# A change to a kernel

A Trainium2 kernel in raw Bass. Each change is traced through the code before it is run; then its result is given, and at the end why.

## The inputs

From the reference program:

~~~python
kernel_name = 'mk_gps_d2_gnn_r64_a6e6fc'
~~~

The reference program's inputs, by name, type and shape:

~~~text
x: float32 [1024, 512]
src: int32 [16384]
dst: int32 [16384]
edge_weight: float32 [16384]
L0_gnn_weight: float32 [512, 512]
L0_mix_ln1_g: float32 [2, 512]
L0_mix_ln1_b: float32 [2, 512]
L0_mix_ln2_g: float32 [2, 512]
L0_mix_ln2_b: float32 [2, 512]
L0_mix_Wq: float32 [2, 512, 512]
L0_mix_bq: float32 [2, 512]
L0_mix_Wk: float32 [2, 512, 512]
L0_mix_bk: float32 [2, 512]
L0_mix_Wv: float32 [2, 512, 512]
L0_mix_bv: float32 [2, 512]
L0_mix_Wo: float32 [2, 512, 512]
L0_mix_bo: float32 [2, 512]
L0_mix_proj: float32 [2, 256, 64]
L0_mix_W1: float32 [2, 512, 2048]
L0_mix_b1: float32 [2, 2048]
L0_mix_W2: float32 [2, 2048, 512]
L0_mix_b2: float32 [2, 512]
L0_ffn_wg: float32 [512, 8]
L0_ffn_bg: float32 [8]
L0_ffn_w1: float32 [8, 512, 1024]
L0_ffn_w3: float32 [8, 512, 1024]
L0_ffn_w2: float32 [8, 1024, 512]
L1_gnn_fc_w: float32 [512, 512]
L1_gnn_fc_b: float32 [512]
L1_gnn_w1_1: float32 [512, 512]
L1_gnn_w2_1: float32 [512, 512]
L1_gnn_b_1: float32 [512]
L1_gnn_w1_2: float32 [512, 512]
L1_gnn_w2_2: float32 [512, 512]
L1_gnn_b_2: float32 [512]
L1_mix_W_v: float32 [512, 512]
L1_mix_W_theta: float32 [512, 512]
L1_ffn_Wa: float32 [3, 160, 160]
L1_ffn_ba: float32 [3, 160]
L1_ffn_Ws: float32 [3, 160, 160]
L1_ffn_bs: float32 [3, 160]
~~~

## The kernel

This version passes the check below. Parts that the changes do not touch are left out, as marked.

~~~python
from contextlib import ExitStack
import math
import numpy as np
import concourse.bass as bass
from concourse import mybir
F32 = mybir.dt.float32
F32R = mybir.dt.float32r
I32 = mybir.dt.int32
U32 = mybir.dt.uint32
ALU = mybir.AluOpType
ACT = mybir.ActivationFunctionType
AX_X = mybir.AxisListType.X
P = 128
N = 1024
D = 512
NT = N // P
NK = D // P
HALF = 512
# ... lines 19 to 24 stand in the diff
MLP = 4
EXPERTS, EF = 8, 1024
FB = EF // D
VISITS = 15
CHUNKS = 23
PAIRS = 8
RING = 4
DEPTH = 2
# ... lines 33 to 37 left out
GE_LO = GE - P
# ... lines 39 to 42 left out
BLK = 2048
SLOTS = 3
# ... lines 45 to 51 left out
def weight_stream():
    order = []
# ... lines 54 to 60 left out
BLOCK_AT = {key: b for b, key in enumerate(STREAM)}
# ... lines 62 to 70 stand in the diff
            stages += [("kd" + s, 8, "AD"), ("qd" + s, 8, "D"), ("eT_a" + s, 4, "D"), ("ctx" + s, 1, "D"), ("csum" + s, 1, "A"),
                       ("o_a" + s, 4, "D"), ("eT_b" + s, 4, "D"), ("o_b" + s, 4, "D")]
        stages += [(f"o_T{l}", 8, "AD"), (f"wo{l}", 8, "D"), (f"y2_T{l}", 8, "AD")]
        for fb in range(MLP):
            stages += [(f"up{l}.{fb}", 8, "A"), (f"down{l}.{fb}", 8, "D")]
    stages += [("gnn", 8, "D"), ("xt_T", 8, "AD"), ("gate", 1, "D"), ("rank", 1, "D"), ("xT0", visit_tiles(0), "AD")]
# ... lines 77 to 80 left out
            stages.append((f"hT{v - 1}", 2 * visit_tiles(v - 1), "AD"))
        stages.append((f"u0.{v}", n, "D"))
        if v:
            stages.append((f"down_e{v - 1}", visit_tiles(v - 1), "A"))
        stages.append((f"g1.{v}", n, "A"))
        if v + 1 < VISITS:
            stages.append((f"xT{v + 1}", visit_tiles(v + 1), "AD"))
        stages.append((f"u1.{v}", n, "D"))
    stages += [(f"hT{VISITS - 1}", 2 * visit_tiles(VISITS - 1), "AD"), (f"down_e{VISITS - 1}", visit_tiles(VISITS - 1), "A")]
# ... lines 90 to 103 left out
    first, who, acts, dones = {}, [], [], []
    for name, count, engines in stages:
        first[name] = len(who)
# ... lines 107 to 111 left out
JOB, WHO, ACTS, DONES = job_plan()
# ... lines 113 to 117 left out
def gps_network(nc, a, out):
# ... lines 119 to 123 left out
    hg_dram = nc.dram_tensor("hg_dram", (N, D), F32, kind="Internal").ap()
    key_dram = nc.dram_tensor("key_dram", (NE,), F32, kind="Internal").ap()
    table_w = nc.dram_tensor("table_w", (TABLE + P, 1), F32, kind="Internal").ap()
    table_c = nc.dram_tensor("table_c", (TABLE + P, 1), F32, kind="Internal").ap()
    slots_x = nc.dram_tensor("slots_x", (CHUNKS * P, D), F32, kind="Internal").ap()
# ... lines 129 to 138 left out
        for fb in range(MLP):
# ... lines 140 to 158 left out
        for fb in range(MLP):
# ... lines 160 to 163 left out
        slot_order += [f"cnt{g}.{q}" for q in range(4)] + [f"gw1.{g}", f"gw2.{g}"]
# ... lines 165 to 171 stand in the diff
    raw_no, split_no, split_count = {}, {}, 0
    for i, b in enumerate(blocks):
        raw_no[b.name] = i
# ... lines 175 to 177 left out
    with ExitStack() as ctx:
        ctx.enter_context(nc.allow_non_contiguous_dma(reason="short parameter vectors laid out as columns"))
        def sem(name):
            return ctx.enter_context(nc.semaphore(name))
        top = [(nc.sbuf_base + 63) // 64 * 64]
        def region(nbytes):
            at = top[0]
            top[0] += (nbytes + 63) // 64 * 64
            assert top[0] <= nc.sbuf_usable_end, (top[0], nc.sbuf_usable_end)
            return at
        def place(name, shape, dtype=F32, at=None):
            size = 4
            for s in shape[1:]:
                size *= s
            return nc.alloc_sbuf_tensor_at(name, shape, dtype, offset=region(size) if at is None else at)
# ... lines 193 to 204 stand in the diff
        h_split = place("h_split", [P, 2, 2, 5, HALF], F32R, at_a + 4 * 12 * HALF)
        at_g = region(4 * NT * D)
# ... lines 207 to 231 stand in the diff
        proj_nat = place("proj_nat", [P, 2, 2, DH])
        proj = place("proj", [P, 2, NBF])
        rowv = place("rowv", [P, 3, D])
        colv = place("colv", [P, DEPTH, 40])
# ... lines 236 to 240 left out
        trash = place("trash", [P, 1])
# ... lines 242 to 251 left out
        wg_raw = place("wg_raw", [P, NK, EXPERTS])
        wg = place("wg", [P, 2, NK, EXPERTS], F32R)
        bg = place("bg", [P, EXPERTS])
# ... lines 255 to 300 left out
        y_T = place("y_T", [2 * GE_LO, N], F32, at_w + 4 * 2 * BLK)
# ... lines 302 to 311 left out
        job_full = sem("job_full")
        job_act = sem("job_act")
        job_done = sem("job_done")
        raw_full = [sem("raw_full0"), sem("raw_full1")]
        squared = sem("squared")
        hidden = sem("hidden")
        qexp_done = sem("qexp_done")
        hi_done = sem("hi_done")
        lo_done = sem("lo_done")
        scaled = sem("scaled")
# ... lines 322 to 327 stand in the diff
        var_ready = sem("var_ready")
        std_ready = sem("std_ready")
        ln_ready = sem("ln_ready")
# ... lines 331 to 333 left out
        hg_stored = sem("hg_stored")
        keys_ready = sem("keys_ready")
        trash_zeroed = sem("trash_zeroed")
# ... lines 337 to 343 stand in the diff
        proj_loaded = sem("proj_loaded")
# ... lines 345 to 351 left out
        slots_zeroed = sem("slots_zeroed")
# ... lines 353 to 374 left out
        ROWS = ["bv0", "bo0", "b20", "bv1", "bo1", "b21", "fc_b", "b_1", "b_2"]
# ... lines 376 to 389 left out
        def _(sp):
# ... lines 391 to 400 left out
            def load(r):
# ... lines 402 to 407 left out
                elif r >= 2 and blocks[r - 2].name in ("deg2", "deg3"):
                    sp.wait_ge(job_full, JOB["deg"] + 1)
                elif r >= 2:
                    free_raw(r)
                if b.name == "hg0":
                    sp.wait_ge(hg_stored, 16 * NT)
                if b.name == "adj0":
                    for s in added:
# ... lines 416 to 429 stand in the diff
                n, at = visit_tiles(v), visit_chunk(v) * P
                sp.dma_start(x_slot[:, v % 2, 0:n, :], slots_x[at:at + n * P, :].rearrange("(t p) d -> p t d", p=P))\
                    .then_inc(x_slot_loaded[v % 2], 16)
            sp.wait_ge(experts_ready, 1)
            for name in ("adj2", "adj3"):
                sp.wait_ge(lo_done, split_no[name] + 1)
            expert = {}
            for b, (v, which, fb) in enumerate(STREAM):
# ... lines 438 to 446 left out
                src = a["L0_ffn_" + which][bass.ds(expert[v], 1)]
                if which == "w2":
                    src = src[:, fb * D:(fb + 1) * D, :].rearrange("o (k p) n -> p (o k) n", p=P)
# ... lines 450 to 463 left out
        def _(pe):
            def bank(n):
                return PS[:, n % BANKS, :]
            def open_job(n):
                if n >= BANKS and "D" in WHO[n - BANKS]:
                    pe.wait_ge(job_done, DONES[n - BANKS])
                elif n >= BANKS:
                    pe.wait_ge(job_act, ACTS[n - BANKS])
# ... lines 472 to 483 left out
            def feature_job(n, act, s, m, c):
                open_job(n)
                for k in range(NK):
                    w = slice(k * D + m * P, k * D + m * P + P)
                    t = slice(k * N + c * HALF, k * N + c * HALF + HALF)
                    mm = split_mm(bank(n), W[:, s, 0, w], W[:, s, 1, w], act[:, 0, t], act[:, 1, t], k == 0, k == NK - 1)
                mm.then_inc(job_full, 1)
# ... lines 491 to 497 left out
            def token_job(n, act, s, t):
                open_job(n)
                token_mms(n, act, s, t).then_inc(job_full, 1)
            def table_job(n, act, s, half):
                open_job(n)
                for r in range(NT):
                    w = slice(r * 256 + half * P, r * 256 + half * P + P)
                    x = slice(r * D, (r + 1) * D)
                    mm = split_mm(bank(n), W[:, s, 0, w], W[:, s, 1, w], act[:, 0, x], act[:, 1, x], r == 0, r == NT - 1)
                mm.then_inc(job_full, 1)
# ... lines 508 to 521 left out
            def all_transposes(stage, src, ready, count):
                for c in range(2):
                    pe.wait_ge(ready, count + c)
                    for j in range(NK):
                        transpose_job(JOB[stage] + 4 * c + j, src, c, j)
            pe.wait_ge(consts, 1)
# ... lines 528 to 535 stand in the diff
            for q in range(3):
# ... lines 537 to 543 stand in the diff
                for i in range(2):
                    mm = pe.transpose(bank(n)[:, i * P:(i + 1) * P], proj_nat[:, i, :, :].rearrange("p a d -> p (a d)"), ident[:, :])
                mm.then_inc(job_full, 1)
                evacuated(f"y_T{l}", 8)
# ... lines 548 to 554 stand in the diff
                    for t in range(NT):
# ... lines 556 to 558 left out
                                           head_sel[:, :], start=True, stop=True)
# ... lines 560 to 566 stand in the diff
                for t in range(NT):
# ... lines 568 to 619 left out
                for c in range(2):
                    evacuated(f"o_b{l}.3", 4)
                    for j in range(NK):
                        transpose_job(JOB[f"o_T{l}"] + 4 * c + j, o_tok, c, j)
# ... lines 624 to 644 stand in the diff
            n = JOB["gate"]
# ... lines 646 to 859 left out
        def _(act):
            def bank(n):
                return PS[:, n % BANKS, :]
            def ask_row(name, after_job):
                if after_job is not None:
                    act.wait_ge(job_done, DONES[after_job])
                act.dma_start(rowv[:, row_at[name] % 3, :], row_src[name].partition_broadcast(P)).then_inc(row_loaded[row_at[name] % 3], 16)
            def split_hi(name):
# ... lines 868 to 873 stand in the diff
                act.activation(W[:, s % SLOTS, 0, :], raw[:, raw_no[name] % 2, :], ACT.Copy).then_inc(hi_done, 1)
# ... lines 875 to 878 left out
            def hi_transposed(stage, op, scale=1.0, bias=0.0):
                for c in range(2):
                    for j in range(NK):
                        n = JOB[stage] + 4 * c + j
                        act.wait_ge(job_full, n + 1)
                        dst = op[:, 0, j * N + c * HALF:j * N + (c + 1) * HALF]
                        if scale is None:
                            act.activation(dst, bank(n), ACT.Identity, scale=bias[0][:, j:j + 1], bias=bias[1][:, j:j + 1])\
                               .then_inc(job_act, 1)
                        else:
                            act.activation(dst, bank(n), ACT.Copy).then_inc(job_act, 1)
            def hi_slot(stage, name):
                s = slot_of[name]
                if s >= SLOTS:
                    act.wait_ge(job_full, slot_last_job[slot_order[s - SLOTS]] + 1)
                for k in range(NK):
                    n = JOB[stage] + k
# ... lines 896 to 925 stand in the diff
                act.activation(proj[DH:P, 1, :], bank(n)[DH:P, 0:NBF], ACT.Copy, scale=NORMALIZER).then_inc(job_act, 1)
                split_hi(f"wk{l}")
                for i, (x, dst) in enumerate((("q", q_T), ("k", k_T))):
                    for j in range(8):
# ... lines 930 to 932 left out
                        act.activation(dst[:, m, c * HALF:(c + 1) * HALF], bank(n), ACT.Identity,
                                       bias=colv[:, l, 8 + 4 * i + m:9 + 4 * i + m]).then_inc(job_act, 1)
# ... lines 935 to 944 left out
                for hp in range(HEADS // 2):
# ... lines 946 to 950 left out
                    def query_exp(t):
                        n = JOB["qd" + s] + t
                        act.wait_ge(job_done, DONES[n])
                        act.activation(G[:, t, :], G[:, t, :], ACT.Exp).then_inc(qexp_done, 1)
# ... lines 955 to 957 left out
                    for h in range(2):
                        act.activation(kd[:, h, :, :], kd[:, h, :, :], ACT.Exp, bias=nkmax[:, h:h + 1]).then_inc(kexp_done, 1)
                    for t in range(4, NT):
                        query_exp(t)
# ... lines 962 to 972 stand in the diff
                        m = fb * 4 + j // 2
                        act.wait_ge(job_full, n + 1)
                        act.activation(G[:, j, :], bank(n), ACT.Gelu, bias=colv[:, l, 24 + m:25 + m]).then_inc(job_act, 1)
# ... lines 976 to 989 left out
            LN1 = 4 * DEPTH + 3
# ... lines 991 to 997 stand in the diff
                split_hi(f"adj{q}")
# ... lines 999 to 1007 left out
            def released(b):
# ... lines 1009 to 1011 left out
                else:
                    stage = f"down_e{v}" if which == "w2" else f"{'g' if which == 'w1' else 'u'}{fb}.{v}"
# ... lines 1014 to 1128 left out
        def _(dve):
            def bank(n):
                return PS[:, n % BANKS, :]
            count = [0]
            def link(ins, loop=0):
                count[0] += 1
                ins.then_inc(dchain, 1)
                dve.wait_ge(dchain, count[0] + loop)
            def layer_norm(i, c, dst):
                for q in range(4):
                    ins = dve.bn_stats(stats[:, q, :], X[:, 4 * c + q, :])
                link(ins)
                for q in range(4):
                    ins = dve.bn_aggr(mv[:, 4 * c + q, :], stats[:, q, :])
                ins.then_inc(var_ready, 1)
                dve.wait_ge(std_ready, i)
                link(dve.reciprocal(rstd[:, 4 * c:4 * c + 4], sd[:, 4 * c:4 * c + 4]))
                for q in range(4):
                    t = 4 * c + q
                    ins = dve.tensor_scalar(dst[:, t, :], X[:, t, :], mv[:, t, 0:1], rstd[:, t:t + 1], ALU.subtract, ALU.mult)
                ins.then_inc(ln_ready, 1)
            def lo_transposed(stage, op, gb=None):
                for c in range(2):
                    for j in range(NK):
                        n = JOB[stage] + 4 * c + j
                        at = slice(j * N + c * HALF, j * N + (c + 1) * HALF)
                        if gb is not None:
                            dve.wait_ge(job_act, ACTS[n])
                            link(dve.tensor_scalar(tmp[:, j % 2, :], bank(n), gb[0][:, j:j + 1], gb[1][:, j:j + 1], ALU.mult, ALU.add))
                            dve.tensor_tensor(op[:, 1, at], tmp[:, j % 2, :], op[:, 0, at].bitcast(F32), ALU.subtract).then_inc(job_done, 1)
                        else:
                            dve.wait_ge(job_act, ACTS[n])
                            dve.tensor_tensor(op[:, 1, at], bank(n), op[:, 0, at].bitcast(F32), ALU.subtract).then_inc(job_done, 1)
            def lo_slot(stage, name):
                s = slot_of[name] % SLOTS
                for k in range(NK):
                    n = JOB[stage] + k
                    at = slice(k * D, (k + 1) * D)
                    dve.wait_ge(job_act, ACTS[n])
                    dve.tensor_tensor(W[:, s, 1, at], bank(n), W[:, s, 0, at].bitcast(F32), ALU.subtract).then_inc(job_done, 1)
# ... lines 1169 to 1190 stand in the diff
            for c in range(2):
# ... lines 1192 to 1197 stand in the diff
            link(ins)
            for i in range(2):
# ... lines 1200 to 1213 stand in the diff
                        at = src[:, j // 2, (j % 2) * HALF:(j % 2 + 1) * HALF]
                        dve.wait_ge(job_act, ACTS[n])
# ... lines 1216 to 1222 stand in the diff
                    if t == 0:
                        dve.wait_ge(job_act, ACTS[JOB[f"dk{l}"]])
# ... lines 1225 to 1228 left out
                for hp in range(HEADS // 2):
# ... lines 1230 to 1272 left out
                    dve.wait_ge(job_act, ACTS[JOB["csum" + s]])
                    for t in range(4):
                        normalise(t)
                    for t in range(4, NT):
# ... lines 1277 to 1283 stand in the diff
                    dve.wait_ge(job_full, n + 1)
                    link(dve.tensor_tensor(X[:, t, :], X[:, t, :], bank(n), ALU.add))
                    dve.tensor_tensor(X[:, t, :], X[:, t, :], rowv[:, row_at[f"bo{l}"] % 3, :], ALU.add).then_inc(job_done, 1)
# ... lines 1287 to 1303 stand in the diff
                        if fb + 1 < MLP:
                            dve.tensor_tensor(X[:, t, :], X[:, t, :], bank(n), ALU.add).then_inc(job_done, 1)
                        else:
                            row_wait(f"b2{l}")
                            link(dve.tensor_tensor(X[:, t, :], X[:, t, :], bank(n), ALU.add))
                            dve.tensor_tensor(X[:, t, :], X[:, t, :], rowv[:, row_at[f"b2{l}"] % 3, :], ALU.add).then_inc(job_done, 1)
# ... lines 1310 to 1317 stand in the diff
                raw_wait(dve, f"x{h}")
                dve.tensor_tensor(X[:, 4 * h:4 * h + 4, :].rearrange("p t n -> p (t n)"),
# ... lines 1320 to 1325 stand in the diff
                n = JOB["gnn"] + t
                dve.wait_ge(job_full, n + 1)
                dve.tensor_tensor(X[:, t, :], X[:, t, :], bank(n), ALU.add).then_inc(job_done, 1)
                if t % 4 == 3:
                    dve.wait_ge(job_done, DONES[n])
# ... lines 1331 to 1335 left out
            sc, ex1, ex2, oh1, oh2, wk = (g8[:, i, :, :] for i in (0, 2, 3, 4, 5, 1))
# ... lines 1337 to 1625 left out
        def _(pool):
            count = [0]
            def link(ins):
                count[0] += 1
                ins.then_inc(pchain, 1)
                pool.wait_ge(pchain, count[0])
            def lo(name):
                r = raw_no[name]
# ... lines 1634 to 1640 stand in the diff
                pool.tensor_tensor(lo_at, raw[:, r % 2, :], hi_at.bitcast(F32), ALU.subtract).then_inc(lo_done, 1)
            link(pool.memset(ident[:, :], 0.0))
            pool.affine_select(out=ident[:, :], in_=ident[:, :], compare_op=ALU.not_equal, fill=1.0, base=0,
                               pattern=[[-1, P]], channel_multiplier=1)
# ... lines 1645 to 1658 left out
            pool.affine_select(out=before_e[:, :, :], in_=ones[:, 0:(EXPERTS + 1) * EXPERTS].rearrange("p (j e) -> p j e", e=EXPERTS),
                               compare_op=ALU.is_gt, fill=0.0, base=0, pattern=[[1, EXPERTS + 1], [-1, EXPERTS]], channel_multiplier=0)
            pool.affine_select(out=upper[:, :], in_=ones[:, :], compare_op=ALU.is_gt, fill=0.0, base=0,
# ... lines 1662 to 1703 stand in the diff
                    c = scattered[0]
                    if c == EC:
# ... lines 1706 to 1751 stand in the diff
            for q in range(4):
                lo(f"adj{q}")
            pool.wait_ge(slots_ready, 1)
            for t in range(NT):
                for c in range(2):
                    pool.indirect_dma_start(out=slots_x, out_offset=bass.IndirectOffsetOnAxis(ap=slot_ix[:, c, t:t + 1].bitcast(U32), axis=0),
                                            in_=G[:, t, :], in_offset=None).then_inc(scattered_x, 16)
# ... lines 1759 to 1770 left out
            def gcn_scale(g, which):
                name = f"gw{which}.{g}"
                beta = float(np.log(1.0 / (g + 1) + 1.0))
                by = 0.1 if which == 2 else 1.0
                r = raw_no[name]
# ... lines 1776 to 1785 stand in the diff
            for tile in (w1_a, w1_r, w2_n):
# ... lines 1787 to 1821 left out
            def rest_split(layer, i):
# ... lines 1823 to 1825 left out
                pool.wait_ge(job_act, ACTS[n])
                if SPLITS[layer, i] > 1:
                    pool.wait_ge(h_split_pool, SPLITS[layer, i] - 1)
                link(pool.tensor_copy(both, full))
# ... lines 1830 to 1836 stand in the diff
    import concourse.bacc as _bacc
# ... lines 1838 to 1849 left out
~~~

## The check

Each version is built for the chip and then run in the instruction-level simulator with its race detector on. The run must end, and the outputs must be finite and agree with the reference within bounds. A version can fail by a data race, a semaphore race, a deadlock, NaN or inf, wrong values, a read of memory that it has not written, or a refusal by the build. The simulator fills memory that was never written with NaN and refuses most reads of bytes that still belong to an earlier tile. The race detector takes semaphore waits and drains, with what follows from them, as order. Queue order serves between TensorE's matmuls and transposes, except in the row-tile case below; on another engine it does not order a compute instruction's write after an earlier compute instruction's read, whatever the distance. It also counts as data races, when nothing orders them, two engines on one PSUM bank and 32-partition quadrant, reads included; two matmuls from different row tiles of one tiling mode into one bank and quadrant; and two Pool instructions in which different Q7 cores both read or both write the same 16 partitions, the cores being counted from each operand's start partition. A wait on an engine's compute instruction covers its earlier compute instructions. Most reads of SBUF or PSUM bytes last written under another tensor's name are refused, padding included.

## Change 1, to the kernel above

~~~diff
--- before.py
+++ after.py
@@ -19,6 +19,8 @@
 NE = 16384
 EC = NE // P
 EB = 4
+EG = 16
+EARLY_BATCHES = 8
 TABLE = N * N
 HEADS, DH, NBF = 8, 64, 256
 VW = DH + 1
@@ -62,9 +64,12 @@
 ON_DVE = [b < 3 or b % 3 == 0 for b in range(len(STREAM))]
 LO_COUNT = [sum(1 for c in range(b + 1) if ON_DVE[c] == ON_DVE[b]) for b in range(len(STREAM))]
 def job_plan():
-    stages = [("xn_T", 8, "AD"), ("gnn_w_T", 4, "AD"), ("hg", 8, "A"), ("edge_T", 1, "D")]
+    stages = [("xn_T", 8, "AD"), ("gnn_w_T", 4, "AD"), ("par_T", 1, "D"), ("hg", 4, "A"), ("y_T0", 8, "AD"), ("hg_late", 4, "A"),
+              ("edge_T", 1, "D")]
     for l in range(DEPTH):
-        stages += [(f"y_T{l}", 8, "AD"), (f"proj{l}", 1, "A"), (f"q{l}", 8, "A"), (f"dq{l}", 1, "A"), (f"k{l}", 8, "A"),
+        if l:
+            stages.append((f"y_T{l}", 8, "AD"))
+        stages += [(f"proj{l}", 1, "A"), (f"q{l}", 8, "A"), (f"dq{l}", 1, "A"), (f"k{l}", 8, "A"),
                    (f"dk{l}", 1, "A"), (f"v{l}", 8, "D"), (f"vsum{l}", 1, "A")]
         for hp in range(HEADS // 2):
             s = f"{l}.{hp}"
@@ -165,7 +170,7 @@
     slot_of = {name: i for i, name in enumerate(slot_order)}
     slot_last_job = {b.name: b.last_job for b in blocks}
     slot_last_job["kv"] = JOB["xkv"] + 7
-    slot_last_job["gnn_w"] = JOB["hg"] + 7
+    slot_last_job["gnn_w"] = JOB["hg_late"] + 3
     slot_last_job["l1_wv"] = JOB["xwv"] + 7
     slot_last_job["l1_wth"] = JOB["theta"] + 7
     slot_last_job["l1_fc"] = JOB["h"] + 7
@@ -193,12 +198,12 @@
         X = place("X", [P, NT, D])
         at_a = region(2 * 4 * 4096)
         op_a = place("op_a", [P, 2, 4096], F32R, at_a)
-        kd = place("kd", [P, 2, NT, NBF], F32, at_a)
-        o_tok = place("o_tok", [P, NT, D], F32, at_a + 4 * 4096)
         at_b = region(2 * 4 * 4096)
         op_b = place("op_b", [P, 2, 4096], F32R, at_b)
-        q_T = place("q_T", [P, NK, N], F32, at_b)
-        k_T = place("k_T", [P, NK, N], F32, at_b + 4 * 4096)
+        kd = place("kd", [P, 2, NT, NBF], F32, at_b)
+        o_tok = place("o_tok", [P, NT, D], F32, at_b + 4 * 4096)
+        q_T = place("q_T", [P, NK, N], F32, at_a)
+        k_T = place("k_T", [P, NK, N], F32, at_a + 4 * 4096)
         xwv = place("xwv", [P, NT, D], F32, at_b)
         theta = place("theta", [P, NT, D], F32, at_b + 4 * 4096)
         h_full = place("h_full", [P, 2, 2, 3, HALF], F32, at_a)
@@ -207,25 +212,28 @@
         G = place("G", [P, NT, D], F32, at_g)
         at_w = region(4 * SLOTS * 2 * BLK)
         W = place("W", [P, SLOTS, 2, BLK], F32R, at_w)
+        hg = place("hg", [P, NT, D], F32, at_w + 4 * 2 * 2 * BLK)
         raw = place("raw", [P, 2, BLK])
         at_v = region(4 * NT * HEADS * VW)
         V = place("V", [P, NT, HEADS, VW], F32, at_v)
         zero = place("zero", [P, 4096], F32, at_v)
-        key_row = place("key_row", [P, EB, P], F32, at_v)
-        w_row = place("w_row", [P, EB, P], F32, at_v + 2048)
-        same = place("same", [P, EB, P], F32, at_v + 4096)
-        picked = place("picked", [P, EB, P], F32, at_v + 6144)
-        edge_int = place("edge_int", [P, 2, P], I32, at_v + 8192)
-        edge_f = place("edge_f", [P, 5, P], F32, at_v + 10240)
+        key_row = place("key_row", [P, 2, EB, P], F32, at_v)
+        w_row = place("w_row", [P, 2, EB, P], F32, at_v + 4096)
+        picked = place("picked", [P, 2, EB, P], F32, at_v + 8192)
         at_e = region(4 * 4 * 4 * P)
         E_T = place("E_T", [P, 4, 4, P], F32, at_e)
         tmp = place("tmp", [P, 2, D], F32, at_e)
+        col_rows = place("col_rows", [2 * 40, P], F32, at_e)
+        edge_int = place("edge_int", [P, 2, P], I32, at_e + 4096)
+        edge_f = place("edge_f", [P, 5, P], F32, at_e + 5120)
         keycols = place("keycols", [P, 3, P])
         edge_ix = place("edge_ix", [P, 2, P], I32)
         edge_add = place("edge_add", [P, 2, P])
-        batch = place("batch", [P, 4, EB])
+        batch = place("batch", [P, 3, EG])
         ident = place("ident", [P, P])
-        lower = place("lower", [P, P])
+        at_o = region(4 * P)
+        order = place("order", [P, P], F32, at_o)
+        scaled_ident = place("scaled_ident", [P, P], F32, at_o)
         ones = place("ones", [P, P])
         eps_ones = place("eps_ones", [P, P])
         head_sel = place("head_sel", [P, 2])
@@ -322,6 +330,7 @@
         raw_added = sem("raw_added")
         x_loaded = sem("x_loaded")
         params_loaded = sem("params_loaded")
+        gate_loaded = sem("gate_loaded")
         nibble_loaded = sem("nibble_loaded")
         row_loaded = [sem(f"row_loaded{i}") for i in range(3)]
         consts = sem("consts")
@@ -337,7 +346,7 @@
         key_stored = sem("key_stored")
         edge_loaded = sem("edge_loaded")
         zeroed = sem("zeroed")
-        edge_row = sem("edge_row")
+        edge_row = [sem("edge_row0"), sem("edge_row1")]
         edge_row_free = sem("edge_row_free")
         edge_ready = sem("edge_ready")
         added = [sem("added_w"), sem("added_c")]
@@ -416,14 +425,33 @@
                         sp.wait_ge(s, 16 * EC)
                 n = b.source.shape[1]
                 sp.dma_start(raw[:, r % 2, :].rearrange("p (k n) -> p k n", k=n), b.source).then_inc(raw_full[r % 2], 16)
+            def edge_rows(b):
+                if b == 0:
+                    sp.wait_ge(zeroed, 64)
+                    sp.wait_ge(key_stored, 16)
+                if b == EARLY_BATCHES:
+                    sp.wait_ge(job_full, JOB["o_T0"])
+                if b >= 2:
+                    sp.wait_ge(edge_row_free, b - 1)
+                at = slice(b * EB * P, (b + 1) * EB * P)
+                sp.dma_start(key_row[:, b % 2, :, :].rearrange("p c j -> p (c j)"), key_dram[at].partition_broadcast(P))\
+                    .then_inc(edge_row[b % 2], 16)
+                sp.dma_start(w_row[:, b % 2, :, :].rearrange("p c j -> p (c j)"), a["edge_weight"][at].partition_broadcast(P))\
+                    .then_inc(edge_row[b % 2], 16)
             first_l1 = raw_no["deg0"]
             store_at = raw_no["gnn_w"] + 3
             for r in range(first_l1):
                 load(r)
                 if r == store_at:
                     for t in range(NT):
-                        sp.wait_ge(job_act, ACTS[JOB["hg"] + t])
-                        sp.dma_start(hg_dram[t * P:(t + 1) * P, :], G[:, t, :]).then_inc(hg_stored, 16)
+                        sp.wait_ge(job_act, ACTS[JOB["hg"] + t if t < 4 else JOB["hg_late"] + t - 4])
+                        sp.dma_start(hg_dram[t * P:(t + 1) * P, :], hg[:, t, :]).then_inc(hg_stored, 16)
+                    for b in range(EARLY_BATCHES):
+                        edge_rows(b)
+                for fb in range(MLP):
+                    if r == raw_no[f"down0.{fb}"] + 2:
+                        for b in range(EARLY_BATCHES + 6 * fb, EARLY_BATCHES + 6 * fb + 6):
+                            edge_rows(b)
             def load_x_slots(v):
                 if v >= 2:
                     sp.wait_ge(job_full, JOB[f"xT{v - 2}"] + visit_tiles(v - 2))
@@ -528,8 +556,15 @@
             all_transposes("xn_T", X, ln_ready, 1)
             weight_transpose("gnn_w_T", "gnn_w")
             evacuated("gnn_w_T", 4)
-            for t in range(NT):
+            n = JOB["par_T"]
+            pe.wait_ge(params_loaded, 16 * PARAMS_MIX)
+            open_job(n)
+            pe.transpose(bank(n)[:, 0:2 * 40], col_rows[:, :], ident[0:2 * 40, 0:2 * 40]).then_inc(job_full, 1)
+            for t in range(4):
                 token_job(JOB["hg"] + t, op_a, slot_of["gnn_w"] % SLOTS, t)
+            all_transposes("y_T0", G, ln_ready, 3)
+            for t in range(4, NT):
+                token_job(JOB["hg_late"] + t - 4, op_a, slot_of["gnn_w"] % SLOTS, t)
             pe.wait_ge(keys_ready, 1)
             n = JOB["edge_T"]
             open_job(n)
@@ -537,7 +572,8 @@
                 mm = pe.transpose(bank(n)[:, q * P:(q + 1) * P], edge_f[:, 2 + q, :], ident[:, :])
             mm.then_inc(job_full, 1)
             for l in range(DEPTH):
-                all_transposes(f"y_T{l}", G, ln_ready, 3 + 4 * l)
+                if l:
+                    all_transposes(f"y_T{l}", G, ln_ready, 3 + 4 * l)
                 n = JOB[f"proj{l}"]
                 pe.wait_ge(proj_loaded, 64 * (l + 1))
                 open_job(n)
@@ -548,7 +584,7 @@
                 for i, (x, w) in enumerate((("q", "wq"), ("k", "wk"))):
                     w_wait(f"{w}{l}")
                     for j in range(8):
-                        feature_job(JOB[f"{x}{l}"] + j, op_a, slot_of[f"{w}{l}"] % SLOTS, j // 2, j % 2)
+                        feature_job(JOB[f"{x}{l}"] + j, op_b, slot_of[f"{w}{l}"] % SLOTS, j // 2, j % 2)
                     n = JOB[f"d{x}{l}"]
                     pe.wait_ge(squared, 16 * l + 8 * i + 8)
                     open_job(n)
@@ -560,7 +596,7 @@
                     mm.then_inc(job_full, 1)
                 w_wait(f"wv{l}")
                 for t in range(NT):
-                    token_job(JOB[f"v{l}"] + t, op_a, slot_of[f"wv{l}"] % SLOTS, t)
+                    token_job(JOB[f"v{l}"] + t, op_b, slot_of[f"wv{l}"] % SLOTS, t)
                 n = JOB[f"vsum{l}"]
                 evacuated(f"v{l}", 8)
                 open_job(n)
@@ -624,21 +660,21 @@
                 evacuated(f"o_T{l}", 8)
                 w_wait(f"wo{l}")
                 for t in range(NT):
-                    token_job(JOB[f"wo{l}"] + t, op_b, slot_of[f"wo{l}"] % SLOTS, t)
+                    token_job(JOB[f"wo{l}"] + t, op_a, slot_of[f"wo{l}"] % SLOTS, t)
                 all_transposes(f"y2_T{l}", G, ln_ready, 5 + 4 * l)
                 evacuated(f"y2_T{l}", 8)
                 for fb in range(MLP):
                     w_wait(f"up{l}.{fb}")
                     for j in range(8):
-                        feature_job(JOB[f"up{l}.{fb}"] + j, op_a, slot_of[f"up{l}.{fb}"] % SLOTS, j // 2, j % 2)
+                        feature_job(JOB[f"up{l}.{fb}"] + j, op_b, slot_of[f"up{l}.{fb}"] % SLOTS, j // 2, j % 2)
                     w_wait(f"down{l}.{fb}")
                     pe.wait_ge(hidden, 8 * (MLP * l + fb) + 8)
                     for t in range(NT):
-                        token_job(JOB[f"down{l}.{fb}"] + t, op_b, slot_of[f"down{l}.{fb}"] % SLOTS, t)
+                        token_job(JOB[f"down{l}.{fb}"] + t, op_a, slot_of[f"down{l}.{fb}"] % SLOTS, t)
             pe.wait_ge(lo_done, split_no["hg1"] + 1)
             for t in range(NT):
                 w_wait(f"adj{t // 2}")
-                table_job(JOB["gnn"] + t, op_a, slot_of[f"adj{t // 2}"] % SLOTS, t % 2)
+                table_job(JOB["gnn"] + t, op_b, slot_of[f"adj{t // 2}"] % SLOTS, t % 2)
             all_transposes("xt_T", G, ln_ready, 4 * DEPTH + 3)
             evacuated("xt_T", 8)
             pe.wait_ge(wg_ready, 1)
@@ -868,6 +904,8 @@
                 s = slot_of[name]
                 if s >= SLOTS:
                     act.wait_ge(job_full, slot_last_job[slot_order[s - SLOTS]] + 1)
+                if name == "wk0":
+                    act.wait_ge(hg_stored, 16 * NT)
                 if name.startswith("gw"):
                     act.wait_ge(scaled, 2 * int(name[4]) + int(name[2]))
                 raw_wait(act, name)
@@ -896,30 +934,32 @@
                     act.wait_ge(job_full, n + 1)
                     act.activation(W[:, s % SLOTS, 0, k * D:(k + 1) * D], bank(n), ACT.Copy).then_inc(job_act, 1)
             for l in range(DEPTH):
-                at = 0
+                at = 40 * l
                 for name, cols in (("ln1_g", 4), ("ln1_b", 4), ("bq", 4), ("bk", 4), ("ln2_g", 4), ("ln2_b", 4), ("b1", 16)):
-                    act.dma_start(colv[:, l, at:at + cols], a["L0_mix_" + name][l].rearrange("(j p) -> p j", p=P))\
+                    act.dma_start(col_rows[at:at + cols, :], a["L0_mix_" + name][l].rearrange("(j p) -> j p", p=P))\
                         .then_inc(params_loaded, 16)
                     at += cols
-            act.dma_start(wg_raw[:, :, :], a["L0_ffn_wg"].rearrange("(k p) e -> p k e", p=P)).then_inc(params_loaded, 16)
-            act.dma_start(bg[:, :], a["L0_ffn_bg"].partition_broadcast(P)).then_inc(params_loaded, 16)
-            for i in range(3):
-                ask_row(ROWS[i], None)
-            act.wait_ge(params_loaded, 16 * PARAMS_MIX)
             act.wait_ge(consts, 1)
             for c in range(2):
                 ln_sqrt(1 + c, c)
             hi_transposed("xn_T", op_a)
             hi_slot("gnn_w_T", "gnn_w")
-            split_hi("wq0")
-            for t in range(NT):
-                n = JOB["hg"] + t
-                act.wait_ge(job_full, n + 1)
-                act.activation(G[:, t, :], bank(n), ACT.Copy).then_inc(job_act, 1)
+            for i in range(3):
+                ask_row(ROWS[i], None)
             for c in range(2):
                 ln_sqrt(3 + c, c)
+            def hg_out(stage, first):
+                for t in range(first, first + 4):
+                    n = JOB[stage] + t - first
+                    act.wait_ge(job_full, n + 1)
+                    act.activation(hg[:, t, :], bank(n), ACT.Copy).then_inc(job_act, 1)
+            hg_out("hg", 0)
+            act.wait_ge(job_done, DONES[JOB["par_T"]])
             for l in range(DEPTH):
-                hi_transposed(f"y_T{l}", op_a, None, (colv[:, l, 0:4], colv[:, l, 4:8]))
+                hi_transposed(f"y_T{l}", op_b, None, (colv[:, l, 0:4], colv[:, l, 4:8]))
+                if l == 0:
+                    split_hi("wq0")
+                    hg_out("hg_late", 4)
                 n = JOB[f"proj{l}"]
                 act.wait_ge(job_full, n + 1)
                 act.activation(proj[0:DH, 0, :], bank(n)[0:DH, 0:NBF], ACT.Copy, scale=NORMALIZER)
@@ -962,11 +1002,11 @@
                     n = JOB["csum" + s]
                     act.wait_ge(job_full, n + 1)
                     act.activation(csum[:, :, :].rearrange("p h d -> p (h d)"), bank(n)[:, 0:2 * VW], ACT.Copy).then_inc(job_act, 1)
-                hi_transposed(f"o_T{l}", op_b)
+                hi_transposed(f"o_T{l}", op_a)
                 split_hi(f"down{l}.0")
                 ln_sqrt(5 + 4 * l, 0)
                 ln_sqrt(6 + 4 * l, 1)
-                hi_transposed(f"y2_T{l}", op_a, None, (colv[:, l, 16:20], colv[:, l, 20:24]))
+                hi_transposed(f"y2_T{l}", op_b, None, (colv[:, l, 16:20], colv[:, l, 20:24]))
                 for fb in range(MLP):
                     for j in range(8):
                         n = JOB[f"up{l}.{fb}"] + j
@@ -991,7 +1031,7 @@
             for h in range(2):
                 act.wait_ge(job_full, JOB["up1.3"] + 8)
                 raw_wait(act, f"hg{h}")
-                act.activation(op_a[:, 0, h * BLK:(h + 1) * BLK], raw[:, raw_no[f"hg{h}"] % 2, :], ACT.Copy).then_inc(hi_done, 1)
+                act.activation(op_b[:, 0, h * BLK:(h + 1) * BLK], raw[:, raw_no[f"hg{h}"] % 2, :], ACT.Copy).then_inc(hi_done, 1)
             for i in range(3):
                 ask_row(ROWS[6 + i], JOB["down1.3"] + 7)
             for q in range(3):
@@ -1169,22 +1209,26 @@
             def row_wait(name):
                 dve.wait_ge(row_loaded[row_at[name] % 3], 16 * (row_at[name] // 3 + 1))
             def edge_batch(b):
-                cs = slice(b * EB, (b + 1) * EB)
-                dve.wait_ge(edge_row, 32 * (b + 1))
-                link(dve.tensor_tensor(same[:, :, :], key_row[:, :, :], keycols[:, 0, cs].unsqueeze(2).to_broadcast([P, EB, P]),
-                                       ALU.is_equal))
-                link(dve.tensor_tensor(picked[:, :, :], same[:, :, :], w_row[:, :, :], ALU.mult))
-                dve.tensor_reduce(edge_add[:, 0, cs], picked[:, :, :], AX_X, ALU.add).then_inc(edge_row_free, 1)
-                link(dve.tensor_reduce(edge_add[:, 1, cs], same[:, :, :], AX_X, ALU.add))
-                link(dve.tensor_tensor(picked[:, :, :], same[:, :, :], lower[:, :].unsqueeze(1).to_broadcast([P, EB, P]), ALU.mult))
-                link(dve.tensor_reduce(batch[:, 0, :], picked[:, :, :], AX_X, ALU.add))
-                link(dve.tensor_scalar(batch[:, 1, :], batch[:, 0, :], 0.0, None, ALU.is_equal))
+                dve.wait_ge(edge_row[b % 2], 32 * (b // 2 + 1))
+                for q in range(EB):
+                    mine = keycols[:, 0, b * EB + q:b * EB + q + 1]
+                    dve.scalar_tensor_tensor(out=picked[:, 0, q, :], in0=key_row[:, b % 2, q, :], scalar=mine, in1=w_row[:, b % 2, q, :],
+                                             op0=ALU.is_equal, op1=ALU.mult)
+                    ins = dve.scalar_tensor_tensor(out=picked[:, 1, q, :], in0=key_row[:, b % 2, q, :], scalar=mine, in1=order[:, :],
+                                                   op0=ALU.is_equal, op1=ALU.mult)
+                ins.then_inc(edge_row_free, 1)
+                dve.wait_ge(edge_row_free, b + 1)
+                link(dve.tensor_reduce(edge_add[:, :, b * EB:(b + 1) * EB], picked[:, :, :, :], AX_X, ALU.add))
+                if b % (EG // EB) < EG // EB - 1:
+                    return
+                cs = slice((b + 1) * EB - EG, (b + 1) * EB)
+                link(dve.tensor_scalar(batch[:, 0, :], edge_add[:, 1, cs], 2.0 * P, None, ALU.is_lt))
                 for i in range(2):
-                    ins = dve.scalar_tensor_tensor(out=batch[:, 2 + i, :], in0=keycols[:, i, cs], scalar=trash[:, :],
-                                                   in1=batch[:, 1, :], op0=ALU.subtract, op1=ALU.mult)
+                    ins = dve.scalar_tensor_tensor(out=batch[:, 1 + i, :], in0=keycols[:, i, cs], scalar=trash[:, :],
+                                                   in1=batch[:, 0, :], op0=ALU.subtract, op1=ALU.mult)
                 link(ins)
                 for i in range(2):
-                    ins = dve.tensor_scalar(edge_ix[:, i, cs], batch[:, 2 + i, :], trash[:, :], None, ALU.add)
+                    ins = dve.tensor_scalar(edge_ix[:, i, cs], batch[:, 1 + i, :], trash[:, :], None, ALU.add)
                 ins.then_inc(edge_ready, 1)
             dve.wait_ge(consts, 1)
             dve.wait_ge(x_loaded, 16 * NT)
@@ -1192,6 +1236,11 @@
                 layer_norm(1 + c, c, X)
             lo_transposed("xn_T", op_a)
             lo_slot("gnn_w_T", "gnn_w")
+            n = JOB["par_T"]
+            dve.wait_ge(job_full, n + 1)
+            dve.tensor_copy(colv[:, :, :].rearrange("p l c -> p (l c)"), bank(n)[:, 0:2 * 40]).then_inc(job_done, 1)
+            for c in range(2):
+                layer_norm(3 + c, c, G)
             dve.wait_ge(edge_loaded, 16 * 3)
             for i in range(2):
                 ins = dve.tensor_copy(edge_f[:, i, :], edge_int[:, i, :])
@@ -1200,14 +1249,14 @@
                 ins = dve.scalar_tensor_tensor(out=edge_f[:, 2 + i, :], in0=edge_f[:, 1 - i, :], scalar=float(N),
                                                in1=edge_f[:, i, :], op0=ALU.mult, op1=ALU.add)
             ins.then_inc(keys_ready, 1)
-            n = JOB["edge_T"]
-            dve.wait_ge(job_full, n + 1)
-            dve.tensor_copy(keycols[:, :, :].rearrange("p a c -> p (a c)"), bank(n)[:, 0:3 * P]).then_inc(job_done, 1)
-            dve.wait_ge(hg_stored, 16 * NT)
-            for c in range(2):
-                layer_norm(3 + c, c, G)
+            dve.wait_ge(job_done, DONES[JOB["par_T"]])
             for l in range(DEPTH):
-                lo_transposed(f"y_T{l}", op_a, (colv[:, l, 0:4], colv[:, l, 4:8]))
+                lo_transposed(f"y_T{l}", op_b, (colv[:, l, 0:4], colv[:, l, 4:8]))
+                if l == 0:
+                    n = JOB["edge_T"]
+                    dve.wait_ge(job_full, n + 1)
+                    dve.tensor_copy(keycols[:, :, :].rearrange("p a c -> p (a c)"), bank(n)[:, 0:3 * P]).then_inc(job_done, 1)
+                    dve.wait_ge(job_done, DONES[n])
                 for i, (x, src) in enumerate((("q", q_T), ("k", k_T))):
                     for j in range(8):
                         n = JOB[f"{x}{l}"] + j
@@ -1216,7 +1265,11 @@
                         if i == 1 and j == 0:
                             dve.wait_ge(job_full, JOB[f"dq{l}"] + 1)
                         dve.tensor_tensor(G[:, j, :], at, at, ALU.mult).then_inc(squared, 1)
+                        if l == 0 and j % 2:
+                            edge_batch(4 * i + j // 2)
                 row_wait(f"bv{l}")
+                if l == 0:
+                    dve.wait_ge(key_stored, 16)
                 for t in range(NT):
                     n = JOB[f"v{l}"] + t
                     dve.wait_ge(job_full, n + 1)
@@ -1277,7 +1330,7 @@
                         e_t(t)
                     for t in range(4, NT):
                         normalise(t)
-                lo_transposed(f"o_T{l}", op_b)
+                lo_transposed(f"o_T{l}", op_a)
                 row_wait(f"bo{l}")
                 for t in range(NT):
                     n = JOB[f"wo{l}"] + t
@@ -1287,17 +1340,17 @@
                     if t % 4 == 3:
                         dve.wait_ge(job_done, DONES[n])
                         layer_norm(5 + 4 * l + t // 4, t // 4, G)
-                lo_transposed(f"y2_T{l}", op_a, (colv[:, l, 16:20], colv[:, l, 20:24]))
+                lo_transposed(f"y2_T{l}", op_b, (colv[:, l, 16:20], colv[:, l, 20:24]))
                 for fb in range(MLP):
                     for j in range(8):
                         n = JOB[f"up{l}.{fb}"] + j
                         m, c = j // 2, j % 2
                         at = slice(m * N + c * HALF, m * N + (c + 1) * HALF)
                         dve.wait_ge(job_act, ACTS[n])
-                        link(dve.tensor_copy(op_b[:, 0, at], G[:, j, :]))
-                        dve.tensor_tensor(op_b[:, 1, at], G[:, j, :], op_b[:, 0, at].bitcast(F32), ALU.subtract).then_inc(hidden, 1)
-                        if l == 0 and j % 2:
-                            edge_batch(8 * fb + j // 2)
+                        link(dve.tensor_copy(op_a[:, 0, at], G[:, j, :]))
+                        dve.tensor_tensor(op_a[:, 1, at], G[:, j, :], op_a[:, 0, at].bitcast(F32), ALU.subtract).then_inc(hidden, 1)
+                        if l == 0 and j % 2 and j < 7:
+                            edge_batch(EARLY_BATCHES + 6 * fb + j // 2)
                     for t in range(NT):
                         n = JOB[f"down{l}.{fb}"] + t
                         dve.wait_ge(job_full, n + 1)
@@ -1310,8 +1363,8 @@
                             if l + 1 < DEPTH and t % 4 == 3:
                                 dve.wait_ge(job_done, DONES[n])
                                 layer_norm(7 + 4 * l + t // 4, t // 4, G)
-                        if l == 0 and t % 2:
-                            edge_batch(8 * fb + 4 + t // 2)
+                        if l == 0 and t % 2 and t < 7:
+                            edge_batch(EARLY_BATCHES + 6 * fb + 3 + t // 2)
             LN1 = 4 * DEPTH + 3
             dve.wait_ge(job_done, DONES[JOB["down1.3"] + 7])
             for h in range(2):
@@ -1320,6 +1373,7 @@
                                   X[:, 4 * h:4 * h + 4, :].rearrange("p t n -> p (t n)"),
                                   raw[:, raw_no[f"x{h}"] % 2, :], ALU.add).then_inc(raw_added, 1)
             dve.wait_ge(raw_added, 2)
+            dve.wait_ge(gate_loaded, 32)
             link(dve.tensor_copy(wg[:, 0, :, :], wg_raw[:, :, :]))
             dve.tensor_tensor(wg[:, 1, :, :], wg_raw[:, :, :], wg[:, 0, :, :].bitcast(F32), ALU.subtract).then_inc(wg_ready, 1)
             for t in range(NT):
@@ -1634,7 +1688,7 @@
                 pool.wait_ge(hi_done, split_no[name] + 1)
                 if name.startswith("hg"):
                     h = int(name[2])
-                    hi_at, lo_at = (op_a[:, i, h * BLK:(h + 1) * BLK] for i in range(2))
+                    hi_at, lo_at = (op_b[:, i, h * BLK:(h + 1) * BLK] for i in range(2))
                 else:
                     s = slot_of[name] % SLOTS
                     hi_at, lo_at = W[:, s, 0, :], W[:, s, 1, :]
@@ -1662,42 +1716,32 @@
                                pattern=[[1, P]], channel_multiplier=-1)
             link(pool.memset(proj[:, :, :], 0.0))
             link(pool.memset(zero[:, :], 0.0))
-            pool.affine_select(out=lower[:, :], in_=ones[:, :], compare_op=ALU.is_gt, fill=0.0, base=0,
-                               pattern=[[-1, P]], channel_multiplier=1).then_inc(consts, 1)
+            pool.affine_select(out=order[:, :], in_=ones[:, :], compare_op=ALU.is_ge, fill=2.0 * P, base=0,
+                               pattern=[[1, P]], channel_multiplier=-1).then_inc(consts, 1)
+            pool.dma_start(bg[:, :], a["L0_ffn_bg"].partition_broadcast(P)).then_inc(gate_loaded, 16)
+            for i, name in enumerate(("src", "dst")):
+                pool.dma_start(edge_int[:, i, :], a[name].rearrange("(c p) -> c p", p=P)).then_inc(edge_loaded, 16)
+            pool.dma_start(edge_f[:, 4, :], a["edge_weight"].rearrange("(c p) -> c p", p=P)).then_inc(edge_loaded, 16)
+            for i in range(2):
+                for h in range(2):
+                    pool.dma_start(proj_nat[:, i, h, :], a["L0_mix_proj"][0][i * P:(i + 1) * P, :]).then_inc(proj_loaded, 16)
+            pool.wait_ge(raw_full[0], 16)
+            pool.wait_ge(raw_full[1], 16)
             for tb in (table_w, table_c):
                 for h in range(2):
                     pool.dma_start(tb[h * (TABLE // 2):(h + 1) * (TABLE // 2), :].rearrange("(p n) o -> p (n o)", p=P), zero[:, :])\
                         .then_inc(zeroed, 16)
             for tb in (table_w, table_c):
                 pool.dma_start(tb[TABLE:TABLE + P, :], zero[:, 0:1]).then_inc(trash_zeroed, 16)
-            pool.wait_ge(zeroed, 64)
-            pool.wait_ge(trash_zeroed, 32)
-            for i, tb in enumerate((table_w, table_c)):
-                n = CHUNKS * P // 2
-                pool.dma_start(slots_x[i * n:(i + 1) * n, :].rearrange("(a b) d -> a (b d)", a=P // 2),
-                               tb[0:n * D, :].rearrange("(a b) o -> a (b o)", a=P // 2)).then_inc(slots_zeroed, 16)
-            for i, name in enumerate(("src", "dst")):
-                pool.dma_start(edge_int[:, i, :], a[name].rearrange("(c p) -> c p", p=P)).then_inc(edge_loaded, 16)
-            pool.dma_start(edge_f[:, 4, :], a["edge_weight"].rearrange("(c p) -> c p", p=P)).then_inc(edge_loaded, 16)
             pool.wait_ge(keys_ready, 1)
             pool.dma_start(key_dram.rearrange("(c p) -> c p", p=P), edge_f[:, 2, :]).then_inc(key_stored, 16)
+            pool.dma_start(wg_raw[:, :, :], a["L0_ffn_wg"].rearrange("(k p) e -> p k e", p=P)).then_inc(gate_loaded, 16)
             def projection(l):
                 if l:
                     pool.wait_ge(job_full, JOB[f"proj{l - 1}"] + 1)
                 for i in range(2):
                     for h in range(2):
                         pool.dma_start(proj_nat[:, i, h, :], a["L0_mix_proj"][l][i * P:(i + 1) * P, :]).then_inc(proj_loaded, 16)
-            def edge_rows(b):
-                if b == 0:
-                    pool.wait_ge(key_stored, 16)
-                    pool.wait_ge(job_full, JOB["o_T0"])
-                else:
-                    pool.wait_ge(edge_row_free, b)
-                    pool.wait_ge(edge_ready, b)
-                at = slice(b * EB * P, (b + 1) * EB * P)
-                pool.dma_start(key_row[:, :, :].rearrange("p c j -> p (c j)"), key_dram[at].partition_broadcast(P)).then_inc(edge_row, 16)
-                pool.dma_start(w_row[:, :, :].rearrange("p c j -> p (c j)"), a["edge_weight"][at].partition_broadcast(P))\
-                    .then_inc(edge_row, 16)
             scattered = [0]
             def scatter(n):
                 for _ in range(n):
@@ -1706,46 +1750,39 @@
                         return
                     if c == 0:
                         pool.wait_ge(slots_zeroed, 32)
-                    if c % EB == 0:
-                        pool.wait_ge(edge_ready, c // EB + 1)
+                    if c % EG == 0:
+                        pool.wait_ge(edge_ready, c // EG + 1)
                     for i, tb in enumerate((table_w, table_c)):
                         if c:
                             pool.wait_ge(added[i], 16 * c)
                         pool.indirect_dma_start(out=tb, out_offset=bass.IndirectOffsetOnAxis(ap=edge_ix[:, i, c:c + 1].bitcast(U32), axis=0),
                                                 in_=edge_add[:, i, c:c + 1], in_offset=None, compute_op=ALU.add).then_inc(added[i], 16)
                     scattered[0] += 1
-            projection(0)
             for l in range(DEPTH):
                 for name in ("wq", "wk", "wv", "wo"):
                     lo(f"{name}{l}")
-                    if l:
+                    if name == "wk" and l == 0:
+                        pool.wait_ge(zeroed, 64)
+                        pool.wait_ge(trash_zeroed, 32)
+                        for i, tb in enumerate((table_w, table_c)):
+                            n = CHUNKS * P // 2
+                            pool.dma_start(slots_x[i * n:(i + 1) * n, :].rearrange("(a b) d -> a (b d)", a=P // 2),
+                                           tb[0:n * D, :].rearrange("(a b) o -> a (b o)", a=P // 2)).then_inc(slots_zeroed, 16)
+                    if l and name != "wq":
                         scatter(5)
                 lo(f"up{l}.0")
                 for hp in range(HEADS // 2):
                     pool.wait_ge(kmax_ready, 4 * l + hp + 1)
                     pool.partition_all_reduce(kmaxp[:, 1, :], kmaxp[:, 0, :], P, bass.bass_isa.ReduceOp.max).then_inc(kmax_all, 1)
-                    if l:
-                        scatter(8)
+                    scatter(7)
                 lo(f"down{l}.0")
                 if l + 1 < DEPTH:
                     projection(l + 1)
                 for fb in range(MLP):
-                    nb = 8 * fb
-                    if l == 0:
-                        for b in range(nb, nb + 4):
-                            edge_rows(b)
-                    else:
-                        scatter(5)
-                    if fb + 1 < MLP:
-                        lo(f"up{l}.{fb + 1}")
-                    if l == 0:
-                        for b in range(nb + 4, nb + 8):
-                            edge_rows(b)
-                        scatter(6)
-                    else:
-                        scatter(5)
-                    if fb + 1 < MLP:
-                        lo(f"down{l}.{fb + 1}")
+                    for name in ("up", "down"):
+                        if fb + 1 < MLP:
+                            lo(f"{name}{l}.{fb + 1}")
+                        scatter(4)
             scatter(EC)
             for h in range(2):
                 lo(f"hg{h}")
@@ -1776,10 +1813,10 @@
                 rb = raw[:, r % 2, :]
                 raw_wait(pool, name)
                 link(pool.tensor_scalar(rb, rb, beta * by, 1.0, ALU.mult, ALU.mult))
-                link(pool.tensor_scalar(lower[:, :], ident[:, :], (1.0 - beta) * by, 1.0, ALU.mult, ALU.mult))
+                link(pool.tensor_scalar(scaled_ident[:, :], ident[:, :], (1.0 - beta) * by, 1.0, ALU.mult, ALU.mult))
                 for k in range(NK):
                     at = slice(k * D + k * P, k * D + (k + 1) * P)
-                    ins = pool.tensor_tensor(raw[:, r % 2, at], raw[:, r % 2, at], lower[:, :], ALU.add)
+                    ins = pool.tensor_tensor(raw[:, r % 2, at], raw[:, r % 2, at], scaled_ident[:, :], ALU.add)
                 ins.then_inc(scaled, 1)
             lo_wait(pool, len(STREAM) - 3)
             lo_wait(pool, len(STREAM) - 2)
@@ -1830,7 +1867,7 @@
                 pool.tensor_tensor(both[low, :], full[low, :], both[low, :].bitcast(F32), ALU.subtract).then_inc(h_split_pool, 1)
             for layer, i in SPLIT_ORDER:
                 rest_split(layer, i)
-PARAMS_MIX = 7 * DEPTH + 2
+PARAMS_MIX = 7 * DEPTH
 PARAMS_NIBBLE = 2 * 25
 def kernel(**inputs):
     import numpy as _np
~~~

### Trace

1. The diff in order.
 - Constants: `EG = 16`, `EARLY_BATCHES = 8`.
 - Jobs: `par_T` is added, `hg` splits into `hg`/`hg_late`, and `y_T0` moves ahead of `edge_T`. `slot_last_job["gnn_w"]` becomes `hg_late`+3.
 - SBUF: `kd`/`o_tok` swap regions with `q_T`/`k_T`. `hg` sits in W slot 2. `key_row`, `w_row` and `picked` get two halves in `at_v`. `edge_int` and `edge_f` move to `at_e`, where `col_rows` is new. `order` and `scaled_ident` share bytes.
 - Semaphores: `gate_loaded` is new and `edge_row` becomes a pair.
 - SP: `edge_rows` arrives, in batches.
 - PE: `par_T` is added, and op_a/op_b are swapped.
 - ACT: parameter rows go to `col_rows`, there is an `hg_stored` wait before `wk0`, and `hg_out` is new.
 - DVE: `edge_batch` is rewritten and moved, and `key_stored` is awaited.
 - Pool: DMAs are reordered, the zeroing waits move, and scatter counts change.
 - `PARAMS_MIX` becomes 14.

2. Job order. DVE closes D jobs as xn_T, gnn_w_T, par_T, y_T0, edge_T. ACT closes xn_T, gnn_w_T, hg (4), y_T0, hg_late (4). PE opens them in plan order. All three match `stages`, so the ACTS and DONES thresholds agree.

3. Parameter columns. `col_rows` is [80, 128] and its rows are 40*l+at, 14 DMAs in all. PE waits `16 * PARAMS_MIX` = 224, then transposes into 80 columns. DVE copies them to `colv`; ACT and DVE both wait `DONES[JOB["par_T"]]`. `tmp` shares bytes 0..4095 of `at_e`, but DVE writes it only after that wait, by which time PE has read `col_rows`.

4. Bytes in `at_e`. The region is 8192 bytes. `edge_int` takes 4096..5119 and `edge_f` 5120..7679, clear of `tmp`. E_T overwrites them later. PE's read is covered by the edge_T job, and the key store's read by `dve.wait_ge(key_stored, 16)` ahead of the V loop.

5. `hg` in slot 2. It is 16384 bytes at offset 32768 of W, exactly slot 2. The slot order is partly left out; `name == "wk0"` marks wk0 as that slot's first user. ACT waits `hg_stored` 128 before splitting wk0, and Pool's `lo` waits `hi_done`. Can this stall? SP stores hg after load gnn_w+3, which needs the block two before to be split. That block is wq0, in the evident order, and its split waits on neither the stores nor wk0. No cycle results.

6. Region swap. q_T is written after q jobs are full, and PE issues those after hg_late has read op_a. kd and o_tok land in op_b after the v jobs have read it. y2_T overwrites kd/o_tok after the PE transposes of o_T. `hidden` writes op_a after up jobs, later than the wo jobs. The `hg` halves in op_b wait `JOB["up1.3"] + 8`. Each overwrite follows a job_full wait on PE.

7. Batch arithmetic. Early: 4*i + j//2 for odd j gives 0..7. Then 8+6*fb+{0,1,2} in up and +{3,4,5} in down: fb=0 gives 8..13, fb=3 gives 26..31. `order` holds 1 where j >= p and 256 where j < p. A first edge sums to at most 128 < 256, so its sum is its exact count; a later duplicate sums to at least 256 and goes to trash. At b=3, 7, ..., 31 sixteen columns are indexed, giving `edge_ready` 1..8. `scatter` asks c//16+1 at every sixteenth chunk, so chunk 112 asks 8, for chunks 112 to 127.

8. Double buffering. Batch b waits `edge_row[b % 2]` >= 32*(b//2+1): b=0 asks 32, b=9 asks 160, b=31 asks 512. SP's rows for b wait `edge_row_free` b-1, meaning batch b-2 has been read, so rows b+2 cannot fill b's count. DVE waits its own `edge_row_free` before the reduce, and the reduce is linked before `picked` is rewritten.

9. Does SP's blocking starve anyone? Rows 0..7 need batches up to 5, which run in the q and k loops with wk0 already loaded. Rows 8..13 follow the load of down0.0's second successor and need batches to 11, in down0.0, whose weights are loaded. Pool's scatter(7) four times reaches chunk 27, needing only `edge_ready` 2. Chunk 32 needs batch 11, which comes in down0.0 with no further load. No ring of waits appears.

10. `zero` against `key_row`. Both start at `at_v`. Readers of `zero` are four table DMAs that increment `zeroed`, and two more: `pool.dma_start(tb[TABLE:TABLE + P, :], zero[:, 0:1]).then_inc(trash_zeroed, 16)`. Those two read bytes 0..3 of each partition. The writer is `edge_rows(0)`, which fills `key_row[:, 0, :, :]`, bytes 0..2047 of `at_v`, from SP. Which waits stand before it? `sp.wait_ge(zeroed, 64)` and `sp.wait_ge(key_stored, 16)`; `trash_zeroed` is not among them.

11. Can another chain carry `trash_zeroed` to SP? Formerly Pool waited `trash_zeroed` 32 straight after the DMAs, ahead of everything else. Now that wait is inside `if name == "wk" and l == 0:`, after `lo("wk0")`. SP reaches rows 0 after load(gnn_w+3), freed by wq0's `lo`, and after the `job_act` waits ahead of the hg stores, which follow ACT and PE work. `key_stored` is raised by a Pool DMA issued after the trash DMAs, but between the two Pool waits only on `keys_ready`, which comes from DVE. None of these follows from `trash_zeroed`.

12. Does the shared Pool queue order them? The Trainium skill's page on DMA says that nothing orders DMAs across the 16 engines, and that the ordering an author has is the completion semaphore. It does say that within one queue of one engine an earlier descriptor has finished reading when a later one completes, so in practice the key store's increments probably follow the trash reads. The check, however, takes semaphore waits and drains as order, and neither ties these accesses. Values would likely be right; the pair stays unordered for the detector.

13. Remaining places. `gate_loaded` 32 covers wg_raw and bg before the DVE split. `scaled_ident` overwrites `order` long after the last batch, through `edge_ready`. Pool's `raw_full` waits of 16 are met by first loads alone, since the next load of each half needs the first one consumed. SBUF growth is about a hundred bytes.

14. Weighing. One fault stands: the DMA read of `zero[:, 0:1]` for the trash rows and the DMA write of `key_row` for batch 0 share bytes, and no wait joins them. It depends on no values, and it is reported unless the detector credits queue order between DMAs. The forecast is a data race.

Verdict before the run: it fails with a data race (chance of passing: 33 in 100).

### Result

The version passed the check. It also gave the right result on a Trainium2 chip.

## Why change 1 passed

A near version failed with a data race:

~~~text
RaceCondition: Single-core race (core 0)
READ(keycols_74) without proper synchronization with prior op WRITE(keycols_74) which is DVE instruction #86, but this READ is only synchronized with DVE instructions through #85.
Prior Instruction I-11599 : DVE TensorCopy wait:S[job_full]>=30 out=[dt.float32@keycols_74_set:[[384, 128], [1, 384]]] in=[dt.float32@PS_set+2560:[[4096, 128], [1, 384]]]  update:S[job_done]++1
[cut]
~~~

From that version to this one:

~~~diff
--- before.py
+++ after.py
@@ -1257,4 +1257,5 @@
                     dve.wait_ge(job_full, n + 1)
                     dve.tensor_copy(keycols[:, :, :].rearrange("p a c -> p (a c)"), bank(n)[:, 0:3 * P]).then_inc(job_done, 1)
+                    dve.wait_ge(job_done, DONES[n])
                 for i, (x, src) in enumerate((("q", q_T), ("k", k_T))):
                     for j in range(8):
~~~

The version holds where `edge_batch` takes keys as per-partition scalars. DVE copies `bank(n)[:, 0:3 * P]` into `keycols`, then `edge_batch(0)` reads `mine = keycols[:, 0, ...]` on the same engine. The line between them is `dve.wait_ge(job_done, DONES[n])`.

The near version lacks only that line. Its message names the write as DVE TensorCopy I-11599, whose operand is `keycols` and whose update is `job_done`, and says the read was synchronized only through instruction #85, with the write being #86. It does not name the reader; likely it is the first `scalar_tensor_tensor` of `edge_batch(0)`. The `edge_row` wait in `edge_batch(0)` is for SP's DMAs and carries nothing from that copy.

The deciding rule is the checker's: waits and drains count as order, so on DVE the read needs a wait that covers the copy, or an explicit drain. The Trainium skill's VectorE page agrees that the pipeline drain does not make a same-engine read-after-write safe; it measured stale per-partition scalars for consecutive instructions, and says one intervening operation removes that. Here two squares intervene, so harm on a chip without the line is not run.

The `zero`/`key_row` pair was not reported. `key_stored` likely covers the reads of `zero` by the trash DMAs, issued earlier on the same Pool queue.

The trace in hindsight. Step 12 went wrong. It set aside the ordering it had itself found: the key store `then_inc(key_stored, 16)` follows the trash DMAs on Pool's queue, and SP waits `sp.wait_ge(key_stored, 16)` before `edge_rows(0)`. It assumed the detector would give this no credit, although within one ring a later packet's write comes after an earlier packet's read. The Trainium skill's DMA page supports the order too: with SWDGE all 16 engines post the increment, and it is a strongly ordered write that lands only after that engine's earlier writes, so the trash copies' reads of `zero` are over. Step 11's "None of these follows from `trash_zeroed`" does not decide it, since the reads of `zero` are ordered without that semaphore. Step 14's "no wait joins them" and its forecast of a data race rest on the same error: `sp.wait_ge(key_stored, 16)` joins the two accesses.

No step visited `keycols`. Step 2 listed edge_T among the jobs, and step 8 checked `picked` and the row buffers, but neither asked who orders the copy into `keycols` before its first scalar read. The printed `dve.wait_ge(job_done, DONES[n])` answers that.

To carry over. When a DVE producer is moved next to its DVE consumer, check that a wait that covers the producer, or an explicit drain, stands between them. Before calling a DMA's read unordered, check whether the awaited semaphore belongs to a later DMA of the same Pool queue that posts from all 16 engines.
